# A change to a kernel

A Trainium2 kernel in raw Bass. Each change is traced through the code before it is run; then its result is given, and at the end why.

## The inputs

From the reference program:

~~~python
kernel_name = 'mk_decoder_preln_d4_seqx_r8_a8f9dd'
~~~

The reference program's inputs, by name, type and shape:

~~~text
x: float32 [64, 64, 128]
ctx_1024: float32 [64, 64, 128]
mask_BxSxS2_bk0: bool [64, 64, 64]
mask_Bx1x1xS2_ff0: float32 [64, 1, 1, 64]
L0_attn_W_query: float32 [128, 128]
L0_attn_W_key: float32 [128, 128]
L0_attn_W_value: float32 [128, 128]
L0_attn_W_proj: float32 [128, 128]
L0_attn_b_proj: float32 [128]
L0_xattn_Wq: float32 [128, 128]
L0_xattn_Wk: float32 [128, 128]
L0_xattn_Wv: float32 [128, 128]
L0_ffn_router_w: float32 [8, 128]
L0_ffn_router_b: float32 [8]
L0_ffn_w1: float32 [8, 128, 512]
L0_ffn_b1: float32 [8, 512]
L0_ffn_w2: float32 [8, 512, 128]
L0_ffn_b2: float32 [8, 128]
L0_ffn_gamma: float32 [128]
L0_ffn_beta: float32 [128]
L1_attn_qkv_w: float32 [384, 128]
L1_attn_qkv_b: float32 [384]
L1_attn_out_w: float32 [128, 128]
L1_attn_out_b: float32 [128]
L1_xattn_Wq: float32 [128, 128]
L1_xattn_bq: float32 [128]
L1_xattn_Wk: float32 [128, 128]
L1_xattn_bk: float32 [128]
L1_xattn_Wv: float32 [128, 128]
L1_xattn_bv: float32 [128]
L1_xattn_rel_table: float32 [129, 8]
L1_ffn_w_gate: float32 [128, 8]
L1_ffn_w_noise: float32 [128, 8]
L1_ffn_Wd: float32 [8, 128, 64]
L1_ffn_bd: float32 [8, 64]
L1_ffn_Wu: float32 [8, 64, 128]
L1_ffn_bu: float32 [8, 128]
L2_attn_ema_delta: float32 [128, 16, 1]
L2_attn_ema_alpha: float32 [128, 16, 1]
L2_attn_ema_beta: float32 [128, 16, 1]
L2_attn_ema_gamma: float32 [128, 16]
L2_attn_ema_omega: float32 [128]
L2_attn_ln_w: float32 [128]
L2_attn_ln_b: float32 [128]
L2_attn_Wv: float32 [256, 128]
L2_attn_bv: float32 [256]
L2_attn_Wmx: float32 [640, 128]
L2_attn_bmx: float32 [640]
L2_attn_Wh: float32 [128, 256]
L2_attn_bh: float32 [128]
L2_attn_qk_gamma: float32 [2, 128]
L2_attn_qk_beta: float32 [2, 128]
L2_attn_rot_alpha: float32 [1, 128]
L2_attn_rot_beta: float32 [1, 128]
L2_xattn_Wqkv: float32 [128, 384]
L2_xattn_bqkv: float32 [384]
L2_xattn_Wqkv_aux: float32 [128, 384]
L2_xattn_bqkv_aux: float32 [384]
L2_xattn_Wo: float32 [128, 128]
L2_xattn_bo: float32 [128]
L2_xattn_g: float32 [16]
L2_ffn_gate_w: float32 [8, 128]
L2_ffn_w1: float32 [8, 256, 128]
L2_ffn_w2: float32 [8, 128, 256]
L2_ffn_w3: float32 [8, 256, 128]
L3_attn_norm1_g: float32 [128]
L3_attn_norm1_b: float32 [128]
L3_attn_qkv_w: float32 [384, 128]
L3_attn_proj_w: float32 [128, 128]
L3_attn_proj_b: float32 [128]
L3_attn_norm2_g: float32 [128]
L3_attn_norm2_b: float32 [128]
L3_attn_fc1_w: float32 [512, 128]
L3_attn_fc1_b: float32 [512]
L3_attn_fc2_w: float32 [128, 512]
L3_attn_fc2_b: float32 [128]
L3_xattn_sim_alpha: float32 [1]
L3_xattn_sim_beta: float32 [1]
L3_ffn_router_w: float32 [16, 128]
L3_ffn_bias: float32 [16]
L3_ffn_gate_w: float32 [16, 128, 128]
L3_ffn_up_w: float32 [16, 128, 128]
L3_ffn_down_w: float32 [16, 128, 128]
L3_ffn_sh_gate_w: float32 [128, 256]
L3_ffn_sh_up_w: float32 [128, 256]
L3_ffn_sh_down_w: float32 [256, 128]
~~~

## The kernel

This version passes the check below. Parts that the changes do not touch are left out, as marked.

~~~python
from contextlib import ExitStack
import numpy as np
import concourse.bass as bass
from concourse import mybir
F32 = mybir.dt.float32
BF16 = mybir.dt.bfloat16
U8 = mybir.dt.uint8
ALU = mybir.AluOpType
ACT = mybir.ActivationFunctionType
AX = mybir.AxisListType
D = 128
B, S = 64, 64
T = B * S
GW = 512
G = T // GW
TPG = GW // 128
H, DH = 16, 8
NQ = 4
LN_EPS = 1e-5
# ... lines 20 to 25 stand in the diff
        self.stack.__enter__()
        return self
    def sem(self, *names):
        new = [self.nc.alloc_semaphore(n) for n in names]
        self.sems += new
        return new if len(new) > 1 else new[0]
    def block(self):
# ... lines 33 to 45 stand in the diff
class Chain:
    def __init__(self, eng, sem, per=0):
        self.eng, self.sem, self.per, self.k, self.base = eng, sem, per, 0, 0
    def turn(self, base):
        assert self.k in (0, self.per), (self.k, self.per)
        self.k, self.base = 0, base * self.per
    def link(self, ins):
        self.k += 1
        ins.then_inc(self.sem, 1)
        self.eng.wait_ge(self.sem, count(self.base + self.k))
class Core:
    def __init__(self, nc, cols, stack, dram):
        self.nc, self.cols, self.dram = nc, cols, dram
        sb = lambda n, s, dt=F32: stack.enter_context(nc.sbuf_tensor(n, s, dt))
        self.x = sb("x_residual", [D, T])
        self.ctx = sb("ctx_features", [D, T])
        self.h = sb("h_normed", [D, T])
        experts = sb("weights_experts", [128, max(cols["l2f"][""], cols["l3f"][""])])
        self.packed = {"first": sb("weights_first", [128, cols["first"][""]]),
                       "shared": sb("weights_shared", [128, cols["shared"][""]]), "l2f": experts, "l3f": experts}
        self.areas = {name: area for area, pieces in cols.items() for name in pieces if name}
        self.ps = stack.enter_context(nc.psum_tensor("banks", [128, 8 * 512], F32))
    def w(self, name):
        area = self.areas[name]
        o, w, rows = self.cols[area][name]
        return self.packed[area][0:rows, o:o + w]
    def bank(self, i, n=512):
        return self.ps[:, i * 512:i * 512 + n]
def layer_norm(k, src, dst, tag, gain=None, bias=None, add_to=None, add=None):
    nc = k.nc
    mean_w, eps = k.w("c_mean"), k.w("c_eps")
    with Stage(nc) as st:
        mean_ready, centred, squared, var_ready, logged, rstd_ready, scaled, normed = st.sem(
            *[f"{tag}_{n}" for n in "mean_ready centred squared var_ready logged rstd_ready scaled normed".split()])
        sq = st.sb(f"{tag}_squares", [D, T])
        with st.block() as block:
            @block.tensor
            def _(pe):
                def mean(g):
                    c = bass.ds(g * GW, GW)
                    nc.tensor.matmul(k.ps[:, c], mean_w, src[:, c]).then_inc(mean_ready, 1)
                def variance(g):
                    c = bass.ds(g * GW, GW)
                    pe.wait_ge(squared, count(g + 1))
                    nc.tensor.matmul(k.ps[:, c], mean_w, sq[:, c]).then_inc(var_ready, 1)
                mean(0)
                mean(1)
                mean(2)
                with pe.Fori(0, G - 3) as g:
                    variance(g)
                    mean(g + 3)
                for g in range(G - 3, G):
                    variance(g)
            @block.scalar
            def _(act):
                nc.scalar.preload_act_table_set("natural_log_exp_and_others")
                def square(g):
                    act.wait_ge(centred, count(g + 1))
                    act.wait_ge(mean_ready, count(1))
                    nc.scalar.activation(sq[:, bass.ds(g * GW, GW)], dst[:, bass.ds(g * GW, GW)],
                                         ACT.Square).then_inc(squared, 1)
                def rstd(g):
                    v = k.ps[:, bass.ts(g, GW)]
                    act.wait_ge(var_ready, count(g + 1))
                    act.wait_ge(mean_ready, count(1))
                    nc.scalar.activation(v, v, ACT.Ln, bias=eps).then_inc(logged, 1)
                    act.wait_ge(mean_ready, count(1))
                    act.wait_ge(logged, count(g + 1))
                    nc.scalar.activation(v, v, ACT.Exp, scale=-0.5).then_inc(rstd_ready, 1)
                square(0)
                square(1)
                with act.Fori(0, G - 2) as g:
                    rstd(g)
                    square(g + 2)
                rstd(G - 2)
                rstd(G - 1)
            @block.vector
            def _(dve):
                def centre(g):
                    c = bass.ds(g * GW, GW)
# ... lines 126 to 151 left out
class Load:
# ... lines 153 to 160 left out
    def finish(self):
# ... lines 162 to 167 left out
        nc.clear_and_free_semaphores(self.loaded)
        nc.all_engine_barrier()
def softmax_attention(k, tag, q, sources, out_w=None, out_b=None, score_bias=None, rel=None, normed=False):
# ... lines 171 to 177 left out
    with Stage(nc) as st:
# ... lines 179 to 472 left out
def l0_xattn(k):
    nc = k.nc
    layer_norm(k, k.x, k.h, "l0x_ln")
    with Stage(nc) as st:
# ... lines 477 to 601 left out
def feed_forward(k, tag, func, chunks, target, out_bias=None, gates=None, tail=None, src=None, store=None):
# ... lines 603 to 606 left out
    with Stage(nc) as st:
# ... lines 608 to 703 left out
def route(k, tag, E, topk, router_w, mode, gates, bias=None, shared=None):
    nc, NT = k.nc, T // 128
    with Stage(nc) as st:
# ... lines 707 to 910 left out
def l1_attn(k):
# ... lines 912 to 914 left out
    with Stage(nc) as st:
# ... lines 916 to 1123 left out
def l1_xattn(k):
# ... lines 1125 to 1130 left out
    with Stage(nc) as st:
# ... lines 1132 to 1200 left out
def l2_attn(k):
# ... lines 1202 to 1204 left out
    with ExitStack() as outer:
# ... lines 1206 to 1210 left out
        with Stage(nc) as st:
# ... lines 1212 to 1299 left out
        with Stage(nc) as st:
# ... lines 1301 to 1455 left out
def l3_attn(k):
    nc = k.nc
    layer_norm(k, k.x, k.h, "l3a_ln")
    with nc.sbuf_tensor("l3a_normed", [D, T], F32) as n:
        layer_norm(k, k.h, n, "l3a_ln1", gain=k.w("l3a_g1"), bias=k.w("l3a_b1"))
        with Stage(nc) as st:
# ... lines 1462 to 1593 left out
def l3_xattn(k):
    nc = k.nc
    layer_norm(k, k.x, k.h, "l3x_ln", add_to=k.x)
    with Stage(nc) as st:
# ... lines 1598 to 1616 left out
        with st.block() as block:
# ... lines 1618 to 1650 left out
                        likeness(g + 1)
                    pe.wait_ge(turned, count(g + 1))
                    pe.wait_ge(x_done, count(g))
                    pe.wait_ge(chosen, count(g + 1))
                    if not last:
                        last_turn()
                    for t in range(TPG):
                        for b in range(2):
                            rows = slice(b * 64, b * 64 + 64)
                            nc.tensor.matmul(k.bank(4 + b)[rows, t * D:t * D + D], pick[rows, 2, t], tm[rows, par, 0, t])
                            m = nc.tensor.matmul(k.bank(6 + b)[rows, t:t + 1], pick[rows, 1, t], ones[rows, :])
                    m.then_inc(agg_mm, 1)
                    pe.wait_ge(ok_ready, count(g + 1))
                    for t in range(TPG):
                        for b in range(2):
                            rows = slice(b * 64, b * 64 + 64)
                            m = nc.tensor.matmul(k.bank(6 + b)[:, t * S:t * S + S], okk[rows, t], sim[rows, par, 1, t])
                    m.then_inc(out_mm, 1)
                turns(pe, step)
            @block.scalar
            def _(act):
                def exp_and_copy(g, par):
                    act.wait_ge(s_mm, count(g + 1))
                    nc.scalar.activation(both(par), k.bank(2), ACT.Exp, scale=neg[:, 0:1], bias=neg[:, 1:2]).then_inc(e_ready, 1)
                    act.wait_ge(turn_mm, count(g + 1))
                    nc.scalar.copy(tm[:, par].rearrange("p a t d -> p (a t d)"), k.ps[:, 0:1024]).then_inc(turned, 1)
                nc.scalar.preload_act_table(ACT.Exp)
                act.wait_ge(ab, count(1))
                exp_and_copy(0, 0)
                def step(g, par, last):
                    if not last:
                        act.wait_ge(chosen, count(g + 1))
                        exp_and_copy(g + 1, 1 - par)
                turns(act, step)
            @block.vector
            def _(dve):
                nc.vector.tensor_scalar(neg[:, :], k.w("l3x_ab"), -1.0, None, ALU.mult).then_inc(ab, 1)
                mx, den, rc = (small[:, i] for i in range(3))
                wide = lambda a: a.unsqueeze(2).broadcast_to([128, TPG, S])
                choice = Chain(dve, choice_step, 5)
                def sigmoid(g, par):
                    dve.wait_ge(e_ready, count(g + 1))
                    nc.vector.tensor_scalar(both(par), both(par), 1.0, None, ALU.add).then_inc(plus_one, 1)
                    dve.wait_ge(plus_one, count(g + 1))
                    nc.vector.reciprocal(both(par), both(par)).then_inc(sim_ready, 1)
                def choose(g, par):
                    choice.turn(g)
                    dve.wait_ge(sim_ready, count(g + 1))
                    choice.link(nc.vector.tensor_reduce(mx, sim[:, par, 0], AX.X, ALU.max))
                    choice.link(nc.vector.tensor_tensor(pick[:, 0], sim[:, par, 0], wide(mx), ALU.is_equal))
                    choice.link(nc.vector.tensor_tensor(pick[:, 0], pick[:, 0], k.w("c_falling").unsqueeze(1)
                                                        .broadcast_to([128, TPG, S]), ALU.mult))
                    choice.link(nc.vector.tensor_reduce(mx, pick[:, 0], AX.X, ALU.max))
                    choice.link(nc.vector.tensor_tensor(pick[:, 1], pick[:, 0], wide(mx), ALU.is_equal))
                    nc.vector.tensor_tensor(pick[:, 2], pick[:, 1], sim[:, par, 0], ALU.mult).then_inc(chosen, 1)
                sigmoid(0, 0)
                choose(0, 0)
                def step(g, par, last):
                    if not last:
                        sigmoid(g + 1, 1 - par)
                    dve.wait_ge(agg_mm, count(g + 1))
                    dve.wait_ge(turned, count(g + 1))
                    for b in range(2):
                        rows = slice(b * 64, b * 64 + 64)
                        nc.vector.tensor_tensor(okk[rows].rearrange("p t d -> p (t d)"), k.bank(4 + b)[rows],
                                                tm[rows, par, 1].rearrange("p t d -> p (t d)"), ALU.add)
                        m = nc.vector.tensor_scalar(den[rows], k.bank(6 + b, TPG)[rows], 1.0, None, ALU.add)
                    m.then_inc(counted, 1)
                    dve.wait_ge(counted, count(g + 1))
                    nc.vector.reciprocal(rc, den).then_inc(inverted, 1)
                    dve.wait_ge(inverted, count(g + 1))
                    nc.vector.tensor_tensor(okk[:, :, :], okk[:, :, :], rc.unsqueeze(2).broadcast_to([128, TPG, D]),
                                            ALU.mult).then_inc(ok_ready, 1)
                    if not last:
                        choose(g + 1, 1 - par)
                    dve.wait_ge(out_mm, count(g + 1))
                    xg = k.x[:, bass.ds(g * GW, GW)].rearrange("p (t b s) -> p b t s", b=2, s=64)
                    for b in range(2):
                        m = nc.vector.tensor_tensor(xg[:, b], xg[:, b],
                                                    k.bank(6 + b, 256).rearrange("p (t s) -> p t s", s=64), ALU.add)
# ... lines 1731 to 1736 stand in the diff
        needed_first = Load(k, [("x", k.x[:, :], dram["x_in"]), ("first", k.packed["first"][:, :], dram["packed_first"])])
        rest = Load(k, [("ctx", k.ctx[:, :], dram["ctx_in"]),
                        ("shared", k.packed["shared"][:, :], dram["packed_shared"]), experts("l2f")])
        needed_first.finish()
        l0_attn(k)
        rest.finish()
        l0_xattn(k)
        l0_ffn(k)
        l1_attn(k)
        l1_xattn(k)
        l1_ffn(k)
        l2_attn(k)
        l2_xattn(k)
        l2_ffn(k)
        last_experts = Load(k, [experts("l3f")])
        l3_attn(k)
# ... lines 1753 to 1758 stand in the diff
    one = np.float32
    c = {}
    c["c_mean"] = np.full((D, D), 1.0 / D, one)
    c["c_eps"] = np.full((D, 1), LN_EPS, one)
    c["c_ident"] = np.eye(128, dtype=one)
    c["c_by_h"] = (np.arange(D)[:, None] // DH % 2 == np.arange(2)).astype(one)
    c["c_by_p"] = (np.arange(D)[:, None] // DH % NQ // 2 == np.arange(2)).astype(one)
    slope = (2.0 ** (-8.0 * np.arange(1, H + 1, dtype=one) / H)).astype(one)
    pos = np.arange(S, dtype=one)
    h, qpos = np.arange(128)[:, None, None, None] // S, np.tile(pos, 2)[:, None, None, None]
    r, p = np.arange(NQ)[None, :, None, None], np.arange(2)[None, None, :, None]
    c["c_alibi"] = np.where(pos > qpos, one(NEG), slope[4 * r + 2 * p + h] * (pos - qpos)).astype(one).reshape(128, -1)
    c["l0a_wq"], c["l0a_wk"], c["l0a_wv"] = n("L0_attn_W_query"), n("L0_attn_W_key"), n("L0_attn_W_value")
    c["l0a_wo"], c["l0a_bo"] = n("L0_attn_W_proj"), col(n("L0_attn_b_proj"))
    w, b = n("L2_xattn_Wqkv"), n("L2_xattn_bqkv")
    c["l2x_wq"], c["l2x_wk"], c["l2x_wv"] = w[:, 0:D], w[:, D:2 * D], w[:, 2 * D:]
    c["l2x_bq"], c["l2x_bk"], c["l2x_bv"] = col(b[0:D]), col(b[D:2 * D]), col(b[2 * D:])
    w, b = n("L2_xattn_Wqkv_aux"), n("L2_xattn_bqkv_aux")
    c["l2x_wka"], c["l2x_wva"], c["l2x_bka"], c["l2x_bva"] = w[:, D:2 * D], w[:, 2 * D:], col(b[D:2 * D]), col(b[2 * D:])
    c["l2x_wo"], c["l2x_bo"] = n("L2_xattn_Wo"), col(n("L2_xattn_bo"))
    c["l2x_gate"] = col(np.repeat(n("L2_xattn_g"), DH))
    w1, w2, b1 = n("L0_ffn_w1")[0], n("L0_ffn_w2")[0], n("L0_ffn_b1")[0]
    for i in range(4):
        r = slice(i * 128, i * 128 + 128)
        c[f"l0f_w1_{i}"], c[f"l0f_b1_{i}"], c[f"l0f_w2_{i}"] = w1[:, r], col(b1[r]), w2[r]
    c["l0f_b2"], c["l0f_gamma"], c["l0f_beta"] = col(n("L0_ffn_b2")[0]), col(n("L0_ffn_gamma")), col(n("L0_ffn_beta"))
    wd, bd, wu = n("L1_ffn_Wd"), n("L1_ffn_bd"), n("L1_ffn_Wu")
    c["l1f_gate"], c["l1f_bu"] = n("L1_ffn_w_gate"), n("L1_ffn_bu")
    for i in range(4):
        e = slice(2 * i, 2 * i + 2)
        c[f"l1f_wd_{i}"] = wd[e].transpose(1, 0, 2).reshape(128, 128)
        c[f"l1f_bd_{i}"], c[f"l1f_wu_{i}"] = col(bd[e]), wu[e].reshape(128, 128)
    w1, w2, w3 = n("L2_ffn_w1"), n("L2_ffn_w2"), n("L2_ffn_w3")
    c["l2f_gate"] = n("L2_ffn_gate_w").T
    for i in range(16):
        e, r = i // 2, slice(i % 2 * 128, i % 2 * 128 + 128)
        c[f"l2f_w1_{i}"], c[f"l2f_w3_{i}"], c[f"l2f_w2_{i}"] = w1[e, r].T, w3[e, r].T, w2[e][:, r].T
    c["l3f_router"] = n("L3_ffn_router_w").T
    c["l3f_bias"] = np.broadcast_to(n("L3_ffn_bias")[None], (128, 16))
    for i in range(16):
        c[f"l3f_g_{i}"], c[f"l3f_u_{i}"], c[f"l3f_d_{i}"] = n("L3_ffn_gate_w")[i], n("L3_ffn_up_w")[i], n("L3_ffn_down_w")[i]
    for i in range(2):
        r = slice(i * 128, i * 128 + 128)
        c[f"l3f_sg_{i}"], c[f"l3f_su_{i}"] = n("L3_ffn_sh_gate_w")[:, r], n("L3_ffn_sh_up_w")[:, r]
        c[f"l3f_sd_{i}"] = n("L3_ffn_sh_down_w")[r]
    c["c_ones_row"] = np.ones((1, 128), one)
    c["c_heads"] = (np.arange(D)[:, None] // DH == np.arange(D) // DH).astype(one)
    c["c_restart"] = np.broadcast_to((np.arange(GW) % S != 0).astype(one)[None], (128, GW))
    c["c_causal"] = (np.arange(128)[:, None] % S <= np.arange(S)).astype(one)
    c["c_pos"] = np.broadcast_to(pos[None], (128, S))
    c["c_falling"] = np.broadcast_to((S - pos)[None], (128, S))
    freqs = np.exp(np.arange(D // 2, dtype=one) * one(-np.log(10000.0) / (D // 2)))
    ang = np.tile(freqs[:, None] * pos[None, :], (2, 2))
    c["c_cos"] = np.cos(ang).astype(one)
    c["c_sin"] = (np.sin(ang) * np.where(np.arange(D) < D // 2, -1.0, 1.0)[:, None]).astype(one)
    w, b = n("L1_attn_qkv_w"), n("L1_attn_qkv_b")
    c["l1a_wq"], c["l1a_wk"], c["l1a_wv"] = w[0:D].T, w[D:2 * D].T, w[2 * D:].T
    c["l1a_bq"], c["l1a_bk"], c["l1a_bv"] = col(b[0:D]), col(b[D:2 * D]), col(b[2 * D:])
    c["l1a_wo"], c["l1a_bo"] = n("L1_attn_out_w").T, col(n("L1_attn_out_b"))
    for x in "qkv":
        c[f"l1x_w{x}"], c[f"l1x_b{x}"] = n(f"L1_xattn_W{x}"), col(n(f"L1_xattn_b{x}"))
    for x in ("ln_w", "ln_b", "bh"):
        c[f"l2a_{x}"] = col(n(f"L2_attn_{x}"))
    c["l2a_delta_alpha"] = np.concatenate([n("L2_attn_ema_delta")[:, :, 0], n("L2_attn_ema_alpha")[:, :, 0]], axis=1)
    c["l2a_beta"], c["l2a_gamma"], c["l2a_omega"] = (n("L2_attn_ema_beta")[:, :, 0], n("L2_attn_ema_gamma"),
                                                     col(n("L2_attn_ema_omega")))
    c["l2a_wv"], c["l2a_bv"] = n("L2_attn_Wv").T, n("L2_attn_bv")[None]
    for i in range(5):
        r = slice(i * D, i * D + D)
        c[f"l2a_wmx{i}"], c[f"l2a_bmx{i}"] = n("L2_attn_Wmx")[r].T, col(n("L2_attn_bmx")[r])
    for i in range(2):
        c[f"l2a_wh{i}"] = n("L2_attn_Wh")[:, i * D:i * D + D].T
    c["l2a_qg"], c["l2a_qb"] = n("L2_attn_qk_gamma").T, n("L2_attn_qk_beta").T
    for x, name in (("ra", "alpha"), ("rb", "beta")):
        v = n(f"L2_attn_rot_{name}")[0]
        c[f"l2a_{x}"], c[f"l2a_{x}s"] = col(v), col(np.roll(v, D // 2))
    w = n("L3_attn_qkv_w")
    c["l3a_wq"], c["l3a_wkv"], c["l3a_wo"] = w[0:D].T, w[D:].T, n("L3_attn_proj_w").T
    c["l3a_bo"] = col(n("L3_attn_proj_b"))
    for i in (1, 2):
# ... lines 1839 to 1890 left out
~~~

## The check

Each version is built for the chip and then run in the instruction-level simulator with its race detector on. The run must end, and the outputs must be finite and agree with the reference within bounds. A version can fail by a data race, a semaphore race, a deadlock, NaN or inf, wrong values, a read of memory that it has not written, or a refusal by the build. The simulator fills memory that was never written with NaN and refuses most reads of bytes that still belong to an earlier tile. The race detector takes semaphore waits and drains, with what follows from them, as order. Queue order serves between TensorE's matmuls and transposes, except in the row-tile case below; on another engine it does not order a compute instruction's write after an earlier compute instruction's read, whatever the distance. It also counts as data races, when nothing orders them, two engines on one PSUM bank and 32-partition quadrant, reads included; two matmuls from different row tiles of one tiling mode into one bank and quadrant; and two Pool instructions in which different Q7 cores both read or both write the same 16 partitions, the cores being counted from each operand's start partition. A wait on an engine's compute instruction covers its earlier compute instructions. Most reads of SBUF or PSUM bytes last written under another tensor's name are refused, padding included.

## Change 1, to the kernel above

~~~diff
--- before.py
+++ after.py
@@ -20,6 +20,7 @@
 NEG = -1.0e30
 LOWEST = -3.0e38
 class Stage:
+    to_clear = []
     def __init__(self, nc):
         self.nc, self.stack, self.sems = nc, ExitStack(), []
     def __enter__(self):
@@ -33,13 +34,18 @@
         engines = (self.nc.vector, self.nc.scalar, self.nc.tensor, self.nc.sync)
         for i, s in enumerate(self.sems):
             engines[i % len(engines)].sem_inc(s, 1)
+        Stage.clear(self.nc)
         self.nc.all_engine_barrier()
+        Stage.to_clear = self.sems
         return self.nc.Block(no_gpsimd_drain=True)
+    @staticmethod
+    def clear(nc):
+        if Stage.to_clear:
+            nc.clear_and_free_semaphores(Stage.to_clear)
+        Stage.to_clear = []
     def sb(self, name, shape, dt=F32):
         return self.stack.enter_context(self.nc.sbuf_tensor(name, shape, dt))
     def __exit__(self, *a):
-        self.nc.clear_and_free_semaphores(self.sems)
-        self.nc.all_engine_barrier()
         return self.stack.__exit__(*a)
 def count(n):
     return n + 1
@@ -1731,6 +1737,7 @@
                     m.then_inc(x_done, 1)
                 turns(dve, step)
 def build(nc, cols, dram, out):
+    Stage.to_clear = []
     with ExitStack() as stack:
         k = Core(nc, cols, stack, dram)
         experts = lambda area: (area + "_experts", k.packed[area][:, 0:cols[area][""]], dram["packed_" + area])
@@ -1753,6 +1760,8 @@
         l3_xattn(k)
         last_experts.finish()
         l3_ffn(k, out)
+        Stage.clear(nc)
+        nc.all_engine_barrier()
 def layout(inp):
     n = lambda name: np.asarray(inp[name])
     col = lambda a: a.reshape(-1, 1)
~~~

### Trace

1. The diff, hunk by hunk.
 - `to_clear = []` is a class attribute of `Stage` that holds a list of semaphores.
 - `block()`: after the loop of `sem_inc(s, 1)` it calls `Stage.clear(self.nc)`, then the existing `all_engine_barrier()`, then sets `Stage.to_clear = self.sems`.
 - `clear(nc)`: calls `clear_and_free_semaphores` on the held list if it is not empty, then empties it.
 - `__exit__` loses `clear_and_free_semaphores(self.sems)` and `all_engine_barrier()`; only the tensor stack closes.
 - `build` starts with `Stage.to_clear = []` and ends with `Stage.clear(nc)` and one barrier.
 No shape, bank, operand or compute instruction changes.

2. Order at one stage boundary. The old sequence for stages N and N+1 is: Block N ends, clear N, barrier, incs of N+1, barrier, Block N+1. The new one is: Block N ends, incs of N+1, clear N, barrier, Block N+1. One barrier out of two goes. Everything inside Block N+1 still has a barrier between it and Block N, and that barrier is the one in `block()`.

3. Question: can the clear of N reach a semaphore while an engine of Block N still waits on it? In the passing code `__exit__` runs `clear_and_free_semaphores(self.sems)` straight after the Block closes, with no `all_engine_barrier()` line in front of it. A check that reports a clear not ordered with a wait accepted that. So whatever orders the clear after the waits lies in the Block's end or in the clear call itself. The new clear has the same position relative to Block N's waits, only with the incs of other semaphores in between. If the Block's end supplies that order, nothing is lost; if the clear call does, the clear is still issued before Block N+1. This closes.

4. Question: do the incs of N+1 hit semaphores that still hold counts, or that a pending clear will zero? Trips with names:
 - Stage 0: `to_clear` is empty, its sems S0 are incremented to 1, `Stage.clear` does nothing, the barrier follows, `to_clear = S0`.
 - Stage 1: `st.sem` allocates S1 while S0 is still allocated, so S1 and S0 are disjoint. S1 goes to 1, S0 is cleared and freed, the barrier follows, `to_clear = S1`.
 - Stage 2: S2 may reuse numbers of S0. The clear of S0 came before stage 1's barrier, and S2's incs come after Block 1. The clear is ordered before them.
 A middle stage repeats stage 2. In the last stage, Sn is cleared by `Stage.clear(nc)` in `build`, after `l3_ffn`, and a barrier ends the program.
 The initial value 1 that `count(n)` returns as `n + 1` therefore stands on a zeroed semaphore each time. For example `act.wait_ge(mean_ready, count(1))` needs 2: one from the inc, one from the first mean matmul. The inc itself is before the barrier, so no wait sees it late.

5. Question: does a `Stage` open more than one block, so that its own sems would be cleared in the middle? A second `block()` in one stage would add another 1 to every semaphore, and `count` allows for only one; the waits in the passing code would then pass early. The printed stages, `layer_norm` and `l3_xattn`, each have one `st.block()`. `l2_attn` opens two `with Stage(nc)` in sequence inside an outer `ExitStack`, each its own stage. The aliasing `Stage.to_clear = self.sems` would matter only for sems added after `block()`, and in `layer_norm` all eight come before it.

6. `needed_first` and `rest` are made before any stage. `rest.finish()` follows `l0_attn`; it ends with `clear_and_free_semaphores(self.loaded)` and a barrier, so the `ctx` and `shared` data are ordered before `l0_xattn` by the finish itself plus the stage barrier. The body of `finish` is partly left out, but is unchanged.

7. `last_experts = Load(k, [experts("l3f")])` is the sharpest place. `packed["l2f"]` and `packed["l3f"]` are the same tensor `weights_experts`, and this DMA overwrites what the matmuls of `l2_ffn` read. Formerly the exit barrier of the last `l2_ffn` stage stood in front. Now only Block's end stands there. Question: can the DMA start while TensorE still reads w2? The clear of step 3 needed every engine's waits to be over at that same point. If that order comes from a barrier with drains at the Block's end, which `no_gpsimd_drain=True` suggests by exempting only gpsimd's drain, the reads are finished and the DMA is ordered. If it came only from the clear call, this DMA would race. The printed lines favour the first: the option names a drain as part of the Block. The loading semaphores for this DMA come from numbers freed no later than `l2_ffn`'s last `block()`, cleared before its barrier, so its increments land on zeros.

8. SBUF reuse. `self.stack.__exit__` frees `sq` and other stage tensors with no barrier at that line. The next stage's tensors can take the same bytes, but engines first touch them within the Block after the barrier of `block()`. For `layer_norm` followed by `l0_xattn`, the new writes fall after that barrier. Any instruction in left-out lines between `with Stage` and `st.block()` would rest on the Block's end as in step 7. PSUM `banks` is one tensor for the whole program, and the same barrier separates its users.

9. Resource growth. Two adjacent stages' semaphores now live together. `layer_norm` has 8 and `l3_xattn` names about 16 in the printed lines. Pairs of this size plus a few load semaphores stay below the 256 on the core, of which some are reserved. Fragmentation is not new: `rest`'s semaphores were live while `needed_first`'s had been freed. Names held together across a boundary are tagged in `layer_norm`; the names of other stages are in left-out lines.

10. End of run and rebuild. The output store of `l3_ffn` is completed, or not, inside its Block as before; the clear after it merely moves from `__exit__` to `build`. `Stage.to_clear = []` at the start of `build` keeps a previous build's handles out.

11. Weighing. No wait threshold or increment changes, the recycled semaphores have a barrier between clear and reuse, and no cycle is created because every engine meets the same barriers. The riskiest access is the `l3f` DMA into `weights_experts`; the Block's closing drain and synchronisation, on which the old clear already relied, orders it. A data race there would be the first failure if that end were weaker. The forecast is a pass.

Verdict before the run: it passes the check (chance of passing: 83 in 100).

### Result

The version passed the check.

## Why change 1 passed

A near version failed with a semaphore race:

~~~text
SemaphoreRace: Activation (I-190) waits for semaphore $106 l0a_ln_var_ready >= 2, which can be met by SP (I-126) (incremented it to 1), PE (I-153) (incremented it to 2) and also by PE (I-153) (incremented it to 2), PE (I-153) (incremented it to 3): on hardware the wait may pass after either.
~~~

From that version to this one:

~~~diff
--- before.py
+++ after.py
@@ -21,4 +21,5 @@
 LOWEST = -3.0e38
 class Stage:
+    to_clear = []
     def __init__(self, nc):
         self.nc, self.stack, self.sems = nc, ExitStack(), []
@@ -34,10 +35,16 @@
         for i, s in enumerate(self.sems):
             engines[i % len(engines)].sem_inc(s, 1)
+        Stage.clear(self.nc)
+        self.nc.all_engine_barrier()
+        Stage.to_clear = self.sems
         return self.nc.Block(no_gpsimd_drain=True)
+    @staticmethod
+    def clear(nc):
+        if Stage.to_clear:
+            nc.clear_and_free_semaphores(Stage.to_clear)
+        Stage.to_clear = []
     def sb(self, name, shape, dt=F32):
         return self.stack.enter_context(self.nc.sbuf_tensor(name, shape, dt))
     def __exit__(self, *a):
-        self.nc.clear_and_free_semaphores(self.sems)
-        self.nc.all_engine_barrier()
         return self.stack.__exit__(*a)
 def count(n):
@@ -1731,4 +1738,5 @@
                 turns(dve, step)
 def build(nc, cols, dram, out):
+    Stage.to_clear = []
     with ExitStack() as stack:
         k = Core(nc, cols, stack, dram)
@@ -1753,4 +1761,6 @@
         last_experts.finish()
         l3_ffn(k, out)
+        Stage.clear(nc)
+        nc.all_engine_barrier()
 def layout(inp):
     n = lambda name: np.asarray(inp[name])
~~~

The place most likely to break is the start of a stage, where one `sem_inc(s, 1)` per semaphore, spread over the vector, scalar, tensor and sync engines, lifts it to the 1 that `count(n)` assumes. The `self.nc.all_engine_barrier()` after that loop keeps it right: every increment of 1 lands before any engine enters the Block.

The near version has no barrier there. Its message shows the result: Activation's wait on `l0a_ln_var_ready >= 2` can be met by SP's increment plus one from PE, or by two from PE. The second case lets `act.wait_ge(var_ready, count(g + 1))` at g = 0 pass on a different set of increments. The rule behind the message is that an increment which a wait for at least a count did not count, and which could stand in for one that it counted, must be ordered after the wait or after the increments that the wait counted; in the second case SP's increment is ordered after neither. The near version's barrier in `__exit__` comes after the Block, too late to order SP's increment before it.

Clearing also holds. Stage N's semaphores are cleared after Block N and before the barrier of stage N+1, and stay allocated until then, so N+1 cannot be given the same ones. Stage N+2 can reuse them only after that barrier. The last set is cleared in `build`, followed by a barrier.

On a chip. No chip run of this version is shown, and a pass in the simulator leaves that open.

The trace in hindsight. Step 4 decided it: incs "before the barrier, so no wait sees it late", and clears ordered before reuse; the near version's message bears out the first half. Step 3 leans on the passing code having the same Block end before its clear; the body of that end is not printed. Step 7 guessed from `no_gpsimd_drain=True` that the Block drains the other engines; the pass shows no race was reported at the `weights_experts` load, without showing which mechanism orders it. Step 5 rested partly on stages whose `st.block()` lines are left out, and step 9's "about 16" on names seen in use, since the allocation line of `l3_xattn` is not printed.

To carry over. When semaphore clears and barriers are moved between stages, check that a barrier still stands between the initial increments and the first wait, and between a clear and the reuse of that semaphore.
